# A change to a kernel

A Trainium2 kernel in raw Bass. Each change is traced through the code before it is run; then its result is given, and at the end why.

## The inputs

From the reference program:

~~~python
kernel_name = 'mk_gnn_resnorm_d2_gnn_r64_11d99d'
~~~

The reference program's inputs, by name, type and shape:

~~~text
x: float32 [50000, 256]
src: int32 [25000]
dst: int32 [25000]
edge_weight: float32 [25000]
node_vec: float32 [50000]
L0_gnn_W_mean: float32 [256, 256]
L0_gnn_b_mean: float32 [256]
L0_gnn_W_ego: float32 [256, 128]
L0_gnn_b_ego: float32 [128]
L0_gnn_W_nb: float32 [256, 128]
L0_gnn_b_nb: float32 [128]
L0_gnn_gate_weight: float32 []
L0_gnn_gate_bias: float32 []
L1_gnn_W1: float32 [4, 256, 256]
L1_gnn_b1: float32 [4, 256]
L1_gnn_W2: float32 [4, 256, 64]
L1_gnn_b2: float32 [4, 64]
L1_gnn_A1: float32 [4, 129, 129]
L1_gnn_ab1: float32 [4, 129]
L1_gnn_A2: float32 [4, 129, 1]
L1_gnn_ab2: float32 [4, 1]
~~~

## The kernel

This version passes the check below. Parts that the changes do not touch are left out, as marked.

~~~python
import numpy as np
import concourse.bass as bass
from concourse import mybir
from contextlib import ExitStack
F32, F32R, F16 = mybir.dt.float32, mybir.dt.float32r, mybir.dt.float16
BF16, I32 = mybir.dt.bfloat16, mybir.dt.int32
ALU, ACT = mybir.AluOpType, mybir.ActivationFunctionType
AX = mybir.AxisListType
P, D = 128, 256
HEADS, HID, FEAT = 4, 256, 64
ATT = 2 * FEAT + 1
EPS = 1e-5
HALF = 5
CHUNK = 4
class Steps:
    def __init__(self, eng, sem):
        self.eng, self.sem, self.base, self.n = eng, sem, 0, 0
    def done(self, ins):
        ins.then_inc(self.sem, 1)
        self.n += 1
    def wait(self, back=0):
        self.eng.wait_ge(self.sem, self.base + (self.n - back))
    def loop(self, n, body):
        first = self.base + self.n
        body(0)
        per = self.base + self.n - first
        if n > 1:
            with self.eng.Fori(1, n) as j:
                self.base, self.n = j * per + first, 0
                body(j)
                assert self.n == per
        self.base, self.n = first + n * per, 0
# ... lines 33 to 63 left out
def after(t, k):
    return not isinstance(t, int) or t >= k
def row1(ap):
    return ap.unsqueeze(0)
def build(nc, x, src, dst, edge_weight, node_vec, W_mean, b_mean, W_ego, b_ego, W_nb, b_nb, gate_weight,
          gate_bias, W1, b1, W2, b2, A1, ab1, A2, ab2, out):
    N, E = x.shape[0], src.shape[0]
    NT = N // P
    ITER = NT // (2 * HALF)
    assert ITER * 2 * HALF == NT
    EC, ER = E // P, E % P
    ET = EC + 1
# ... lines 76 to 78 left out
    with ExitStack() as ctx:
        def sb(n, s, d=F32):
            return ctx.enter_context(nc.sbuf_tensor(n, s, d))
        def sem(n):
            return ctx.enter_context(nc.semaphore(n))
        part = [ExitStack()]
        def tmp(n, s, d=F32):
            return part[0].enter_context(nc.sbuf_tensor(n, s, d))
        def give_back():
# ... lines 88 to 94 stand in the diff
        rec_mid = nc.dram_tensor("rec_mid", [P * ET, 4], F32).ap()
        edge_tab = nc.dram_tensor("edge_tab", [ET, P, 2 * D], F32).ap()
        DIG = 256
        ident = sb("ident", [P, P])
# ... lines 99 to 105 stand in the diff
        bias3 = sb("bias3", [3, NB], BF16)
        gwb = sb("gwb", [P, 2])
        w_node = sb("w_node", [P, 2, 384])
        w_nb = sb("w_nb", [P, 2, 384])
# ... lines 110 to 119 left out
        rec = sb("rec", [P, ET, 4])
        tmp_i = sb("tmp_i", [P, 2, ET], I32)
# ... lines 122 to 126 left out
        pad_neg = sb("pad_neg", [P, ET])
# ... lines 128 to 140 stand in the diff
        ones16 = sb("ones16", [P, P], F16)
# ... lines 142 to 149 stand in the diff
        in_sem = sem("inputs_loaded")
# ... lines 151 to 155 left out
        s_bias = sem("bias_parts")
# ... lines 157 to 163 stand in the diff
        pool_hop, dve_hop = sem("pool_hop"), sem("dve_hop")
        pc = [0]
        with nc.Block() as block:
            @block.sync
            def _(sp):
                n = [0]
                def load(dst_, src_):
                    sp.dma_start(dst_, src_).then_inc(in_sem, 16)
                    n[0] += 1
                sp.wait_ge(const_ready, 1)
# ... lines 174 to 207 left out
                sp.wait_ge(s_bias, 1)
                for k in range(3):
                    sp.dma_start(bias3[k:k + 1, :], bias_part[:, k, :]).then_inc(s_bias3, 16)
                sp.wait_ge(s_bias3, 48)
            loaded = pc[0]
            @block.gpsimd
            def _(pool):
# ... lines 215 to 220 left out
                hop.wait()
# ... lines 222 to 231 left out
                hop.wait()
# ... lines 233 to 236 left out
                hop.wait()
                pool.sem_inc(const_ready, 1)
            @block.scalar
# ... lines 240 to 252 stand in the diff
                v = nc.vector
                st = Steps(dve, dve1)
# ... lines 255 to 264 left out
                st.done(v.tensor_single_scalar(tmp_i[:, 1, :], tmp_i[:, 0, :], DIG - 1, ALU.bitwise_and))
                st.wait()
# ... lines 267 to 280 stand in the diff
                st.done(v.tensor_tensor(rest_down[:, :], rest16[:, :], ident[:, :], ALU.subtract))
                st.wait()
                st.done(v.scalar_tensor_tensor(out=rest_down[:, :], in0=ident[:, :], scalar=-float(BASE),
# ... lines 284 to 297 left out
                v.tensor_copy(bias_part[:, 2, :], bias_row[:, :]).then_inc(s_bias, 1)
# ... lines 299 to 305 stand in the diff
        stats = tmp("stats", [P, TEN, 6])
# ... lines 307 to 310 left out
        nb_s = tmp("nb_s", [P, TEN])
        x_in = [sem(f"x_in{s}") for s in range(2)]
        h_out = [sem(f"h_out{s}") for s in range(2)]
        o_out = [sem(f"o_out{s}") for s in range(2)]
        xt_ready, xt_copied, p_ready = sem("xt_ready"), sem("xt_copied"), sem("p_ready")
        a_done, h_done, s_done = sem("a_done"), sem("h_done"), sem("s_done")
        mv_done, var_ready, sd_ready, r_done, nb_ready, o_done = (sem(n) for n in (
            "mv_done", "var_ready", "sd_ready", "r_done", "nb_ready", "o_done"))
        x_main = x[0:P * NT].rearrange("(p t) d -> p t d", p=P)
        c_main = hc_tab[0:P * NT].rearrange("(p t) two d -> p t two d", p=P)
        h_main = hc_tab[0:P * NT].rearrange("(p t) two d -> p t two d", p=P)
# ... lines 322 to 328 stand in the diff
        first_at = tmp("first_at", [P, 2 * DIG])
# ... lines 330 to 332 left out
        sel_i = tmp("sel_i", [P, SR, 2, CHUNK], I32)
        idx1 = tmp("idx1", [P, SR, CHUNK], I32)
        rec_slot = tmp("rec_slot", [P, SR, CHUNK, 4])
# ... lines 336 to 342 stand in the diff
        slot_full = sem("slot_full")
        rec_out = [sem(f"rec_out{b}") for b in range(SR)]
        rec_in = sem("rec_in")
        CHUNKS_IN = [len(range(b, NCH, SR)) for b in range(SR)]
# ... lines 347 to 353 stand in the diff
        all_one = tmp("all_one", [P, ET])
        row_a = tmp("row_a", [P, ET])
        row_b = tmp("row_b", [P, ET])
        own_row = tmp("own_row", [P, 1])
# ... lines 358 to 380 stand in the diff
            return j - begin // TEN + w // TEN, w % TEN
# ... lines 382 to 400 left out
        with nc.Block() as block:
            @block.sync
            def _(sp):
                def load(j, s):
                    if later(j):
                        sp.wait_ge(a_done, j * TEN + (s + 1) * HALF - TEN)
                    sp.dma_start(X[s][:, :, :], x_main[:, bass.ds(j * TEN + s * HALF, HALF), :])\
# ... lines 408 to 422 stand in the diff
                    elif s == 0:
# ... lines 424 to 440 stand in the diff
                for s in range(2):
                    store_o(ITER - 2, s)
                    half(ITER - 1, s, False)
                for s in range(2):
                    store_o(ITER - 1, s)
                for s in range(2):
# ... lines 447 to 453 stand in the diff
                sp.wait_ge(o_out[0], 16 * ITER + 16)
            @block.gpsimd
            def _(pool):
# ... lines 457 to 479 stand in the diff
                            pool.wait_ge(rec_out[b], (n + k * CHUNKS_IN[b]) * 64)
                        pool.sem_inc(pool_hop, 1)
                        g.tensor_copy(rec_slot[:, b, :, :], source[:, bass.ds(c * CHUNK, CHUNK), :])\
                            .then_inc(slot_full, 1)
                    def place(c, b, n):
# ... lines 485 to 487 left out
                        for q in range(CHUNK):
                            g.indirect_dma_start(out=table,
                                                 out_offset=bass.IndirectOffsetOnAxis(idx1[:, b, q:q + 1], 0),
                                                 in_=rec_slot[:, b, q, :], in_offset=None).then_inc(rec_out[b], 16)
# ... lines 492 to 495 left out
                g.dma_start(rec2[:, :, :], rec_mid.rearrange("(p t) f -> p t f", p=P)).then_inc(rec_in, 16)
                pool.wait_ge(rec_in, 16)
                sort_pass(1, rec2, rec_tab)
                flat = rec_tab.rearrange("(p t) f -> p t f", p=P)
                g.dma_start(rec[:, :, :], flat).then_inc(rec_in, 16)
                with nc.allow_non_contiguous_dma(reason="one key for each partition"):
                    g.dma_start(edge_key[0:P - 1, 0:1], flat[1:P, 0, 0:1]).then_inc(rec_in, 16)
                    g.dma_start(edge_key[1:P, 1:2], flat[0:P - 1, ET - 1, 0:1]).then_inc(rec_in, 16)
                pool.wait_ge(c_zeroed, 16 * (NT // ZT + 2))
                pool.wait_ge(tab_ready, 1)
                def index(t, q, n):
                    if q % RS:
                        return
                    many = min(RS, ET - t) if isinstance(t, int) else RS
                    if after(t, 2 * RS):
                        for r in range(RS):
                            pool.wait_ge(cn_out[r], (n * 2 + q // RS - 1) * 16)
                    pool.sem_inc(pool_hop, 1)
                    g.tensor_copy(e_idx[:, q:q + many, :], idx_s[:, bass.ds(t, many), :]).then_inc(i_full, many)
                def fetch(t, q, n):
                    pool.wait_ge(i_full, t + 1)
                    if after(t, RS):
                        pool.wait_ge(acc_ready, t - (RS - 1))
                    pool.sem_inc(pool_hop, 1)
                    g.indirect_dma_start(out=xg[q % RS][:, :], out_offset=None, in_=x,
                                         in_offset=bass.IndirectOffsetOnAxis(e_idx[:, q, 0:1], 0))\
                        .then_inc(xg_in[q % RS], 16)
                def put(t, q, n):
                    pool.wait_ge(cn_ready, t + 1)
                    pool.sem_inc(pool_hop, 1)
                    g.indirect_dma_start(out=hc_halves, out_offset=bass.IndirectOffsetOnAxis(e_idx[:, q, 2:3], 0),
                                         in_=cn[q % RS][:, :], in_offset=None, bounds_check=last_half, oob_is_err=False)\
                        .then_inc(cn_out[q % RS], 16)
                ringed(pool, ET, 2 * RS, [(put, 10), (index, 0), (fetch, 0)])
                for q in range(RS):
                    pool.wait_ge(cn_out[q], SLOTS[q] * 16)
# ... lines 532 to 538 stand in the diff
            def _(act):
                a = nc.scalar
                def copy_x(t, i):
# ... lines 542 to 544 left out
                    a.activation(xT[i % XR][:, :], bank[0][:, 0:D], ACT.Copy).then_inc(xt_copied, 1)
# ... lines 546 to 557 left out
                def norm(t, half, i):
                    s, k = i // HALF, i % HALF
# ... lines 560 to 584 stand in the diff
                    if not isinstance(t, int) or 1 <= t <= ET:
                        main_part(t - 1, (k - 1) % RS, r * 2 + (k - 1) // RS)
                def side(j, i, part):
                    now = j * TEN + i if isinstance(j, int) else None
                    for k, begin in enumerate((SORT1, SORT2)):
                        if part == 1 + k or now is not None and begin <= now < begin + PAIRS:
                            select(k, *pairs(j, i, begin))
                    if part == 3 or now is not None and SUMS < now:
# ... lines 593 to 600 stand in the diff
                    if now == FIX + 3:
                        act.wait_ge(turned, ET + 1)
                        a.activation(accT[0][:, :], bank[5][:, 0:D], ACT.Copy).then_inc(turned_out, 1)
# ... lines 604 to 629 left out
            def _(dve):
                v = nc.vector
                st = Steps(dve, dve3)
                def first(t, i):
                    s, k = i // HALF, i % HALF
                    dve.wait_ge(p_ready, t + 1)
                    if after(t, TEN):
# ... lines 637 to 655 stand in the diff
                    for k in range(n):
                        ins = v.bn_aggr(mv[:, s * HALF + k, :], stats[:, s * HALF + k, :])
                    ins.then_inc(mv_done, 1)
# ... lines 659 to 668 left out
                def count_tile(t, q):
                    if after(t, 8):
                        dve.wait_ge(oh_used, t - 7)
                    for d in range(2):
                        ins = v.tensor_scalar(oh[:, q, d * DIG:(d + 1) * DIG], iota_d[:, :],
                                              dig[:, d, bass.ds(t, 1)], None, ALU.is_equal)
                    ins.then_inc(oh_ready, 1)
# ... lines 676 to 687 left out
                def second_digits():
                    dve.wait_ge(rec_in, 16)
# ... lines 690 to 732 left out
                def sort_step(k, begin, j, i, part):
                    now = j * TEN + i if isinstance(j, int) else None
# ... lines 735 to 747 left out
                key = rec[:, :, 0]
                def tables():
                    dve.wait_ge(rec_in, 64)
                    st.done(v.memset(all_one[:, :], 1.0))
                    st.done(v.memset(acc[RS - 1][:, :], 0.0))
                    st.done(v.memset(same[:, :], 0.0))
                    st.done(v.memset(idx_s[:, :, :], 0))
                    st.done(v.tensor_scalar(own_row[:, :], iota_p[:, :], 2.0, float(2 * N + 1), ALU.mult, ALU.add))
                    st.wait()
                    st.done(v.tensor_tensor(same[:, 1:ET], rec[:, 1:ET, 0], rec[:, 0:ET - 1, 0], ALU.is_equal))
                    st.done(v.tensor_tensor(goes_on[:, :], rec[:, 0, 0:1], edge_key[:, 1:2], ALU.is_equal))
                    st.done(v.tensor_tensor(ends[:, ET - 1:ET], rec[:, ET - 1, 0:1], edge_key[:, 0:1], ALU.not_equal))
                    st.done(v.tensor_scalar(pad_neg[:, :], key, float(N), None, ALU.is_ge))
                    st.done(v.tensor_copy(idx_s[:, :, 0], rec[:, :, 1]))
                    st.done(v.tensor_scalar(idx_s[:, :, 1], key, float(N - 1), None, ALU.min))
                    st.done(v.tensor_scalar(row_a[:, :], key, 2.0, 1.0, ALU.mult, ALU.add))
                    st.wait()
                    st.done(v.tensor_scalar(ends[:, 0:ET - 1], same[:, 1:ET], -1.0, 1.0, ALU.mult, ALU.add))
                    st.done(v.tensor_scalar(in_head[:, :], key, rec[:, 0, 0:1], goes_on[:, :], ALU.is_equal,
                                            ALU.mult))
# ... lines 768 to 793 left out
                    st.done(v.tensor_tensor(idx_s[:, :, 3], key, ends[:, :], ALU.add))
# ... lines 795 to 803 stand in the diff
                    dve.sem_inc(tab_ready, 1)
                def fix_rows():
                    st.done(v.tensor_tensor(fix_i[:, 1:2], head_n[:, 2:3], rec[:, 0, 0:1], ALU.add))
                    st.done(v.scalar_tensor_tensor(out=head_n[:, 3:4], in0=rec[:, 0, 0:1], scalar=2.0,
                                                   in1=head_n[:, 2:3], op0=ALU.mult, op1=ALU.add))
                    st.done(v.tensor_tensor_scan(count[:, :], same[:, :], all_one[:, :], 0.0, ALU.mult, ALU.add))
                    dve.wait_ge(first_turned, 1)
                    st.done(v.scalar_tensor_tensor(out=earlier_same[:, :], in0=bank[5][:, 0:P],
                                                   scalar=rec[:, ET - 1, 0:1], in1=below[:, :], op0=ALU.is_equal,
                                                   op1=ALU.mult))
                    st.wait()
                    st.done(v.tensor_scalar(fix_i[:, 0:1], head_n[:, 3:4], 1.0, None, ALU.add))
                    st.wait()
                    dve.sem_inc(mask_ready, 1)
                def fix_degree():
                    dve.wait_ge(carry_out, 1)
                    st.done(v.tensor_copy(deg_all[:, 0:1], bank[4][:, D:D + 1]))
# ... lines 821 to 825 left out
                    st.done(v.reciprocal(deg_all[:, 1:2], deg_all[:, 0:1]))
# ... lines 827 to 841 stand in the diff
                        dve.wait_ge(turned, t - (RS - 1))
                    if after(t, 1):
                        dve.wait_ge(acc_ready, t)
# ... lines 845 to 860 stand in the diff
                        for t, k, r in tiles24(j, i, CNT):
                            if not isinstance(t, int) or t < ET:
# ... lines 863 to 871 left out
                    if now == TABLES + 1:
# ... lines 873 to 879 stand in the diff
                def round_(j, part):
                    hround[0] = j
                    for i in range(TEN):
                        first(j * TEN + i, i)
# ... lines 884 to 907 left out
            def _(pe):
                t_ = nc.tensor
                def turn(t, i, jx):
# ... lines 911 to 917 left out
                    ins.then_inc(xt_ready, 1)
                def product(t, i):
# ... lines 920 to 927 left out
                    ins.then_inc(p_ready, 1)
                def count_tile(t, q):
                    pe.wait_ge(oh_ready, t + 1)
                    t_.matmul(bank[5][:, :], ones16[:, :], oh[:, q, :], start=isinstance(t, int) and t == 0,
                              stop=isinstance(t, int) and t == ET - 1, skip_group_check=True).then_inc(oh_used, 1)
# ... lines 933 to 941 left out
                def rest(k, s, w):
# ... lines 943 to 953 left out
                def sort_step(k, s, w, r):
                    if isinstance(s, int) and s == 0:
                        start_places(k)
                    else:
                        rest(k, s - 1, w - 1)
# ... lines 959 to 975 stand in the diff
                    if not isinstance(t, int) or t < ET:
                        turn_sum(t, k % RS)
                    if not isinstance(t, int) or 1 <= t <= ET:
                        product_sum(t - 1, (k - 1) % RS)
# ... lines 980 to 985 left out
                def turn_carry():
                    pe.wait_ge(carry_out, 1)
                    for c in range(2):
                        ins = t_.transpose(bank[5][:, c * P:(c + 1) * P], carry[:, c * P:(c + 1) * P], ident[:, :])
# ... lines 990 to 996 stand in the diff
                    ins.then_inc(prod_ready, 1)
                def side(j, i, part):
                    now = j * TEN + i if isinstance(j, int) else None
# ... lines 1000 to 1006 left out
                    if part == 3 or now is not None and SUMS < now:
                        for t, k, r in tiles24(j, i, SUMS, 1):
# ... lines 1009 to 1014 stand in the diff
                        {1: carries, 2: turn_carry, 4: product_carry}[now - FIX]()
# ... lines 1016 to 1025 left out
                product(NT, 0)
# ... lines 1027 to 1033 stand in the diff
        u_mv = [tmp(f"u_mv{s}", [P, 4, 2]) for s in range(2)]
# ... lines 1035 to 1047 left out
        base_ready = sem("base_ready")
# ... lines 1049 to 1055 stand in the diff
         cat_ready, f_turned, f_ready, a_ready, at_read, dots_done, sc_done, el_full) = (sem(n) for n in names)
        x_out = [sem(f"x_out{s}") for s in range(2)]
        f_out = [sem(f"f_out{s}") for s in range(2)]
        with nc.Block() as block:
            @block.gpsimd
            def _(pool):
                g = nc.gpsimd
                def fetch(u, s):
                    if after(u, 2):
                        pool.wait_ge(u_in[s], (u - s) * 32)
                        pool.wait_ge(u_sum, u - 1)
                    pool.sem_inc(pool_hop, 1)
                    g.tensor_copy(u_idx[:, s, :, :], idx_s[:, bass.ds(u * 2, 2), :]).then_inc(u_full, 1)
                    pool.wait_ge(u_full, u + 1)
                    pool.sem_inc(pool_hop, 1)
                    for b in range(2):
                        g.indirect_dma_start(out=u_hc[s][:, b, :], out_offset=None, in_=hc_rows,
                                             in_offset=bass.IndirectOffsetOnAxis(u_idx[:, s, b, 1:2], 0))\
                            .then_inc(u_in[s], 16)
                        g.indirect_dma_start(out=u_hc[s][:, 2 + b, :], out_offset=None, in_=hc_rows,
                                             in_offset=bass.IndirectOffsetOnAxis(u_idx[:, s, b, 0:1], 0))\
                            .then_inc(u_in[s], 16)
                def start_scores(u, s):
                    for b in range(2):
# ... lines 1080 to 1082 left out
                        g.tensor_copy(e_pool[:, b, 0:1], rec[:, bass.ds(u * 2 + b, 1), 2]).then_inc(el_full, 1)
# ... lines 1084 to 1107 left out
            def _(act):
# ... lines 1109 to 1112 left out
                def norm(u, s):
# ... lines 1114 to 1117 left out
                    for k in range(4):
                        a.activation(u_x[s][:, k, :], u_h[s][:, k, :], ACT.Identity, bias=u_nb[:, k:k + 1],
                                     scale=u_r[:, k:k + 1]).then_inc(v_x, 1)
                def high(u, s):
# ... lines 1122 to 1124 left out
                    for c in range(2):
                        a.activation(xh[:, c, :], bank[c][:, :], ACT.Copy).then_inc(t_high, 1)
# ... lines 1127 to 1132 left out
                def features(u, k):
# ... lines 1134 to 1136 left out
                    for h in range(2):
                        a.activation(catT[k][:, h, :, :], bank[4 + k][:, h * 2 * P:(h + 1) * 2 * P]
                                     .rearrange("p (b e) -> p b e", b=2), ACT.Identity,
                                     bias=b2c[:, 2 * k + h:2 * k + h + 1]).then_inc(cat_ready, 1)
# ... lines 1141 to 1148 left out
            def _(dve):
                v = nc.vector
                def stat(u, s):
                    dve.wait_ge(u_in[s], (u - s) * 32 + 64)
# ... lines 1153 to 1160 stand in the diff
                    dve.wait_ge(v_stat, u * 4 + 4)
# ... lines 1162 to 1166 left out
                def scale(u, s):
# ... lines 1168 to 1564 left out
~~~

## The check

Each version is built for the chip and then run in the instruction-level simulator with its race detector on. The run must end, and the outputs must be finite and agree with the reference within bounds. A version can fail by a data race, a semaphore race, a deadlock, NaN or inf, wrong values, a read of memory that it has not written, or a refusal by the build. The simulator fills memory that was never written with NaN and refuses most reads of bytes that still belong to an earlier tile.

## Change 1, to the kernel above

~~~diff
--- before.py
+++ after.py
@@ -88,7 +88,9 @@
             part[0].close()
             part[0] = ExitStack()
         bank = [ctx.enter_context(nc.psum_tensor(f"bank{i}", [P, 512], F32)) for i in range(8)]
-        hc_tab = nc.dram_tensor("hc_tab", [N + P, 2, D], F32).ap()
+        U = D + P
+        GATE, OMG = D, D + 1
+        hc_tab = nc.dram_tensor("hc_tab", [N + P, 2, U], F32).ap()
         hc_rows = hc_tab.rearrange("n two d -> n (two d)")
         hc_halves = hc_tab.rearrange("n two d -> (n two) d")
         rec_tab = nc.dram_tensor("rec_tab", [P * ET, 4], F32).ap()
@@ -99,7 +101,7 @@
         iota_d = sb("iota_d", [P, DIG], F16)
         iota_p = sb("iota_p", [P, 1])
         below = sb("below", [P, P])
-        zero_row = sb("zero_row", [P, D])
+        zero_row = sb("zero_row", [P, U])
         ones3 = sb("ones3", [3, P], BF16)
         NB = 512
         AB = HEADS * ATT
@@ -128,13 +130,11 @@
         head_n = sb("head_n", [P, 4])
         fix_i = sb("fix_i", [P, 4], I32)
         earlier_same = sb("earlier_same", [P, P])
-        gate_e = sb("gate_e", [P, ET, 2])
         score = sb("score", [P, ET, HEADS])
         wgt = sb("wgt", [P, ET, HEADS])
         e_idx = sb("e_idx", [P, 24, 4], I32)
         nv = sb("nv", [P, NT + 1])
-        gate_n = sb("gate_n", [P, NT + 1])
-        omg_n = sb("omg_n", [P, NT + 1])
+        gates = sb("gates", [P, NT + 1, 2])
         dig = sb("dig", [P, 2, ET])
         earlier16 = sb("earlier16", [P, P], F16)
         rest16 = sb("rest16", [P, P], F16)
@@ -142,8 +142,6 @@
         one_row = sb("one_row", [P, DIG])
         BASE = 1 << 15
         assert P * ET < BASE
-        nv_idx = sb("nv_idx", [P, ET], I32)
-        nv_mask = sb("nv_mask", [P, 4, ET])
         ident16 = sb("ident16", [P, P], F16)
         earlier_up = sb("earlier_up", [P, P], F16)
         rest_down = sb("rest_down", [P, P], F16)
@@ -157,7 +155,7 @@
         s_bias3 = sem("bias3_loaded")
         c_zeroed = sem("c_zeroed")
         ZT = 15
-        assert NT % (2 * ZT) == 0
+        assert NT % ZT == 0
         dve1 = sem("dve1")
         act1 = sem("act1")
         act_hop = sem("act_hop")
@@ -240,13 +238,13 @@
             def _(act):
                 st = Steps(act, act1)
                 act.wait_ge(in_sem, loaded)
-                st.done(nc.scalar.activation(gate_n[:, :], nv[:, :], ACT.Sigmoid, bias=gwb[:, 1:2], scale=gwb[:, 0:1]))
-                st.wait()
-                st.done(nc.scalar.activation(omg_n[:, :], gate_n[:, :], ACT.Copy, bias=1.0, scale=-1.0))
+                st.done(nc.scalar.activation(gates[:, :, 0], nv[:, :], ACT.Sigmoid, bias=gwb[:, 1:2], scale=gwb[:, 0:1]))
+                st.wait()
+                st.done(nc.scalar.activation(gates[:, :, 1], gates[:, :, 0], ACT.Copy, bias=1.0, scale=-1.0))
                 st.done(nc.scalar.activation(w1h[:, :, :], w1f[:, :, :], ACT.Copy))
                 rest = N - P * NT
                 act.dma_start(hc_tab[P * NT:N, 1, :], zero_row[0:rest, :]).then_inc(c_zeroed, 16)
-                act.dma_start(hc_tab[N:N + P, :, :], zero_row[:, :].unsqueeze(1).to_broadcast([P, 2, D]))\
+                act.dma_start(hc_tab[N:N + P, :, :], zero_row[:, :].unsqueeze(1).to_broadcast([P, 2, U]))\
                     .then_inc(c_zeroed, 16)
             @block.vector
             def _(dve):
@@ -267,14 +265,8 @@
                 st.done(v.tensor_copy(dig[:, 0, :], tmp_i[:, 1, :]))
                 st.wait()
                 st.done(v.tensor_single_scalar(tmp_i[:, 1, :], tmp_i[:, 0, :], 8, ALU.arith_shift_right))
-                st.done(v.tensor_single_scalar(nv_idx[:, :], tmp_i[:, 0, :], 2, ALU.arith_shift_right))
                 st.wait()
                 st.done(v.tensor_copy(dig[:, 1, :], tmp_i[:, 1, :]))
-                st.wait()
-                st.done(v.tensor_single_scalar(tmp_i[:, 1, :], tmp_i[:, 0, :], 3, ALU.bitwise_and))
-                st.wait()
-                for k in range(4):
-                    st.done(v.tensor_single_scalar(nv_mask[:, k, :], tmp_i[:, 1, :], k, ALU.is_equal))
                 st.done(v.tensor_copy(ident16[:, :], ident[:, :]))
                 st.done(v.scalar_tensor_tensor(out=earlier_up[:, :], in0=ident[:, :], scalar=float(BASE),
                                                in1=below[:, :], op0=ALU.mult, op1=ALU.add))
@@ -299,7 +291,7 @@
         give_back()
         TEN = 2 * HALF
         X = [tmp(f"X{s}", [P, HALF, D]) for s in range(2)]
-        H = [tmp(f"H{s}", [P, HALF, D]) for s in range(2)]
+        H = [tmp(f"H{s}", [P, HALF, D + 2]) for s in range(2)]
         O = [tmp(f"O{s}", [P, HALF, D]) for s in range(2)]
         XR = 5
         xT = [tmp(f"xT{b}", [P, D]) for b in range(XR)]
@@ -322,7 +314,6 @@
         o_main = out[0:P * NT].rearrange("(p t) d -> p t d", p=P)
         PAIRS = ET // 2
         rec2 = tmp("rec2", [P, ET, 4])
-        nv_got = tmp("nv_got", [P, ET, 4])
         oh = tmp("oh", [P, 8, 2 * DIG], F16)
         hist = tmp("hist", [P, 2 * DIG])
         scan = tmp("scan", [P, 2 * DIG])
@@ -336,7 +327,6 @@
         junk = tmp("junk", [P, 2, 2, DIG])
         first_low = tmp("first_low", [P, 2 * DIG])
         BANKS = ((4, 6), (5, 7))
-        nv_in, nv_step = sem("nv_in"), sem("nv_step")
         oh_ready, oh_used, first_ready, look_b = (sem(n) for n in "oh_ready oh_used first_ready look_b".split())
         pair_ready, look_a, sel_a, sel_b, conv_done, conv_shifted, idx_ready = (sem(n) for n in (
             "pair_ready look_a sel_a sel_b conv_done conv_shifted idx_ready").split())
@@ -347,7 +337,6 @@
         RS = 12
         SLOTS = [len(range(q, ET, RS)) for q in range(RS)]
         BIG = float(1 << 20)
-        share = tmp("share", [P, ET, 2])
         ends = tmp("ends", [P, ET])
         in_head = tmp("in_head", [P, ET])
         count = tmp("count", [P, ET])
@@ -358,23 +347,24 @@
         goes_on = tmp("goes_on", [P, 1])
         xg = [tmp(f"xg{q}", [P, D]) for q in range(RS)]
         acc = [tmp(f"acc{q}", [P, D]) for q in range(RS)]
-        cn = [tmp(f"cn{q}", [P, D]) for q in range(RS)]
+        cn = [tmp(f"cn{q}", [P, U]) for q in range(RS)]
         accT = [tmp(f"accT{b}", [P, D]) for b in range(2)]
         carry = tmp("carry", [P, D])
-        head_c = tmp("head_c", [P, D])
+        head_c = tmp("head_c", [P, U])
+        carry_c = tmp("carry_c", [P, U])
         deg_all = tmp("deg_all", [P, 2])
-        tab_ready, dve3, act3 = sem("tab_ready"), sem("dve3"), sem("act3")
+        tab_ready, dve3 = sem("tab_ready"), sem("dve3")
         i_full = sem("i_full")
         xg_in = [sem(f"xg_in{q}") for q in range(RS)]
         cn_out = [sem(f"cn_out{q}") for q in range(RS)]
-        acc_ready, turned, turned_out, prod_ready, main_ready, cn_ready = (sem(n) for n in (
-            "acc_ready", "turned", "turned_out", "prod_ready", "main_ready", "cn_ready"))
+        acc_ready, turned, turned_out, prod_ready, cn_ready = (sem(n) for n in (
+            "acc_ready", "turned", "turned_out", "prod_ready", "cn_ready"))
         first_turned, mask_ready, carry_ready, carry_out, head_in, fix_ready, fix_out = (sem(n) for n in (
             "first_turned", "mask_ready", "carry_ready", "carry_out", "head_in", "fix_ready", "fix_out"))
         LASTR = (ET - 1) % RS
         CNT, FIRST, SORT1, SORT2, TABLES, SUMS, FIX = 0, 83, 85, 189, 291, 293, 378
         AT = [0, 2, 4, 7, 9, 12, 14, 16, 19, 21]
-        SIDE_LAG = 5
+        TURNS, PRODS = (3, 4), (5, 6, 7)
         LOOPS = ((2, 8), (10, 18), (19, 28), (30, 37))
         def run(j, i, begin):
             w = i - begin % TEN
@@ -408,15 +398,15 @@
                         .then_inc(x_in[s], 16)
                 def store(j, s):
                     sp.wait_ge(h_done, j * TEN + (s + 1) * HALF)
-                    sp.dma_start(h_main[:, bass.ds(j * TEN + s * HALF, HALF), 0, :], H[s][:, :, :])\
+                    sp.dma_start(h_main[:, bass.ds(j * TEN + s * HALF, HALF), 0, 0:D + 2], H[s][:, :, :])\
                         .then_inc(h_out[s], 16)
                 def store_o(j, s):
                     sp.wait_ge(o_done, j * TEN + (s + 1) * HALF)
                     sp.dma_start(o_main[:, bass.ds(j * TEN + s * HALF, HALF), :], O[s][:, :, :])\
                         .then_inc(o_out[s], 16)
-                def clear(j, s):
-                    sp.dma_start(c_main[:, bass.ds((j * 2 + s) * ZT, ZT), 1, :],
-                                 zero_row[:, :].unsqueeze(1).to_broadcast([P, ZT, D])).then_inc(c_zeroed, 16)
+                def clear(j):
+                    sp.dma_start(c_main[:, bass.ds(j * ZT, ZT), 1, :],
+                                 zero_row[:, :].unsqueeze(1).to_broadcast([P, ZT, U])).then_inc(c_zeroed, 16)
                 def half(j, s, clears):
                     if not isinstance(j, int) or j < ITER - 1:
                         load(j + 1, s)
@@ -424,17 +414,17 @@
                         sp.wait_ge(a_done, NT - HALF)
                         sp.dma_start(X[0][:, 0, :], x[N - P:N]).then_inc(x_in[0], 16)
                     store(j, s)
-                    if clears:
-                        clear(j, s)
+                    if clears and s == 0:
+                        clear(j)
                 load(0, 0)
                 load(0, 1)
                 for s in range(2):
                     half(0, s, True)
-                with sp.Fori(1, NT // ZT // 2) as j:
+                with sp.Fori(1, NT // ZT) as j:
                     for s in range(2):
                         store_o(j - 1, s)
                         half(j, s, True)
-                with sp.Fori(NT // ZT // 2, ITER - 1) as j:
+                with sp.Fori(NT // ZT, ITER - 1) as j:
                     for s in range(2):
                         store_o(j - 1, s)
                         half(j, s, False)
@@ -447,7 +437,7 @@
                     sp.wait_ge(h_out[s], 16 * ITER)
                     sp.wait_ge(o_out[s], 16 * ITER)
                 sp.wait_ge(h_done, NT + 1)
-                sp.dma_start(hc_tab[N - P:N, 0, :], H[0][:, 0, :]).then_inc(h_out[0], 16)
+                sp.dma_start(hc_tab[N - P:N, 0, 0:D + 2], H[0][:, 0, :]).then_inc(h_out[0], 16)
                 sp.wait_ge(o_done, NT + 1)
                 sp.dma_start(out[N - P:N], O[0][:, 0, :]).then_inc(o_out[0], 16)
                 sp.wait_ge(h_out[0], 16 * ITER + 16)
@@ -457,23 +447,6 @@
                 g = nc.gpsimd
                 last = pool.to_reg(N - 1)
                 last_half = pool.to_reg(2 * (N + P) - 1)
-                last_four = pool.to_reg(N // 4 - 1)
-                hop = Steps(pool, nv_step)
-                hop.done(g.memset(nv_got[:, :, :], 0.0))
-                hop.wait()
-                for t in range(ET):
-                    g.indirect_dma_start(
-                        out=nv_got[:, t, :], out_offset=None, in_=node_vec.rearrange("(n four) -> n four", four=4),
-                        in_offset=bass.IndirectOffsetOnAxis(nv_idx[:, t:t + 1], 0),
-                        bounds_check=last_four, oob_is_err=False).then_inc(nv_in, 16)
-                pool.wait_ge(nv_in, 16 * ET)
-                hop.done(g.tensor_tensor(nv_got[:, :, :], nv_got[:, :, :],
-                                         nv_mask[:, :, :].rearrange("p k t -> p t k"), ALU.mult))
-                hop.wait()
-                hop.done(g.tensor_tensor(nv_got[:, :, 0:2], nv_got[:, :, 0:2], nv_got[:, :, 2:4], ALU.add))
-                hop.wait()
-                hop.done(g.tensor_tensor(rec[:, :, 3], nv_got[:, :, 0], nv_got[:, :, 1], ALU.add))
-                hop.wait()
                 def sort_pass(k, source, table):
                     def fill(c, b, n):
                         if k or after(c, SR):
@@ -532,7 +505,7 @@
                 g.dma_start(head_c[:, :], hc_tab[N:N + P, 1, :]).then_inc(head_in, 16)
                 pool.wait_ge(fix_ready, 1)
                 g.indirect_dma_start(out=hc_halves, out_offset=bass.IndirectOffsetOnAxis(fix_i[:, 0:1], 0),
-                                     in_=carry[:, :], in_offset=None, bounds_check=last_half, oob_is_err=False)\
+                                     in_=carry_c[:, :], in_offset=None, bounds_check=last_half, oob_is_err=False)\
                     .then_inc(fix_out, 16)
                 pool.wait_ge(fix_out, 16)
             @block.scalar
@@ -560,25 +533,19 @@
                     act.wait_ge(nb_ready, half + 1)
                     if after(t, TEN) and k == 0:
                         act.wait_ge(o_out[s], (half - s) * 8)
-                    a.activation(O[s][:, k, :], H[s][:, k, :], ACT.Identity, bias=nb_s[:, i:i + 1],
+                    a.activation(O[s][:, k, :], H[s][:, k, 0:D], ACT.Identity, bias=nb_s[:, i:i + 1],
                                  scale=r_s[:, i:i + 1]).then_inc(o_done, 1)
-                def gates():
-                    act.wait_ge(rec_in, 64)
-                    a.activation(gate_e[:, :, 1], rec[:, :, 3], ACT.Sigmoid, bias=gwb[:, 1:2], scale=gwb[:, 0:1])\
-                        .then_inc(act3, 1)
-                    act.wait_ge(act3, 1)
-                    a.activation(gate_e[:, :, 0], gate_e[:, :, 1], ACT.Copy, bias=1.0, scale=-1.0).then_inc(act3, 1)
                 def copy_sum(t, q):
                     act.wait_ge(turned, t + 1)
                     if after(t, 2):
                         act.wait_ge(prod_ready, t - 1)
-                    a.activation(accT[q % 2][:, :], bank[3][:, 0:D], ACT.Copy).then_inc(turned_out, 1)
+                    a.activation(accT[q % 2][:, :], bank[TURNS[q % 2]][:, 0:D], ACT.Copy).then_inc(turned_out, 1)
                 def main_part(t, q, n):
                     act.wait_ge(prod_ready, t + 1)
                     if after(t, RS):
                         act.wait_ge(cn_out[q], n * 16)
-                    a.activation(cn[q][:, :], bank[4 + q % 4][:, 0:D], ACT.Copy, scale=share[:, bass.ds(t, 1), 0])\
-                        .then_inc(main_ready, 1)
+                    a.activation(cn[q][:, :], bank[PRODS[q % 3]][:, 0:U], ACT.Copy, scale=row_b[:, bass.ds(t, 1)])\
+                        .then_inc(cn_ready, 1)
                 def sums(t, k, r):
                     if not isinstance(t, int) or t < ET:
                         copy_sum(t, k % RS)
@@ -593,8 +560,6 @@
                         for t, k, r in tiles24(j, i, SUMS, 1):
                             if not isinstance(t, int) or t <= ET:
                                 sums(t, k, r)
-                    if now == TABLES + 1:
-                        gates()
                     if now == FIX + 1:
                         act.wait_ge(carry_ready, 1)
                         a.activation(carry[:, :], bank[4][:, 0:D], ACT.Copy).then_inc(carry_out, 1)
@@ -637,19 +602,22 @@
                         dve.wait_ge(o_done, t - (TEN - 1))
                         if k == 0:
                             dve.wait_ge(h_out[s], (t - i) // TEN * 16 if isinstance(t, int) else hround[0] * 16)
-                    v.scalar_tensor_tensor(out=H[s][:, k, :], in0=bank[1 + i % 2][:, 0:D],
-                                           scalar=omg_n[:, bass.ds(t, 1)], in1=X[s][:, k, :], op0=ALU.mult,
+                    if k == 0:
+                        many = HALF if not isinstance(t, int) or t < NT else 1
+                        v.tensor_copy(H[s][:, 0:many, D:D + 2], gates[:, bass.ds(t, many), :])
+                    v.scalar_tensor_tensor(out=H[s][:, k, 0:D], in0=bank[1 + i % 2][:, 0:D],
+                                           scalar=gates[:, bass.ds(t, 1), 1], in1=X[s][:, k, :], op0=ALU.mult,
                                            op1=ALU.add).then_inc(a_done, 1)
                 def add(t, i):
                     s, k = i // HALF, i % HALF
                     dve.wait_ge(a_done, t + 1)
-                    v.scalar_tensor_tensor(out=H[s][:, k, :], in0=bank[1 + i % 2][:, D:2 * D],
-                                           scalar=gate_n[:, bass.ds(t, 1)], in1=H[s][:, k, :], op0=ALU.mult,
+                    v.scalar_tensor_tensor(out=H[s][:, k, 0:D], in0=bank[1 + i % 2][:, D:2 * D],
+                                           scalar=gates[:, bass.ds(t, 1), 0], in1=H[s][:, k, 0:D], op0=ALU.mult,
                                            op1=ALU.add).then_inc(h_done, 1)
                 def stat(t, i):
                     s, k = i // HALF, i % HALF
                     dve.wait_ge(h_done, t + 1)
-                    v.bn_stats(stats[:, i, :], H[s][:, k, :]).then_inc(s_done, 1)
+                    v.bn_stats(stats[:, i, :], H[s][:, k, 0:D]).then_inc(s_done, 1)
                 def variances(t_end, half, s, n):
                     dve.wait_ge(s_done, t_end)
                     dve.sem_inc(dve_hop, 1)
@@ -795,9 +763,6 @@
                     st.wait()
                     dve.sem_inc(tab_ready, 1)
                 def shares():
-                    dve.wait_ge(act3, 2)
-                    st.done(v.tensor_tensor(share[:, :, 0], gate_e[:, :, 0], row_b[:, :], ALU.mult))
-                    st.done(v.tensor_tensor(share[:, :, 1], gate_e[:, :, 1], row_b[:, :], ALU.mult))
                     st.done(v.tensor_scalar(head_n[:, 2:3], head_n[:, 1:2], -BIG, BIG, ALU.mult, ALU.add))
                     st.done(v.tensor_scalar(pad_neg[:, :], pad_neg[:, :], -1e30, None, ALU.mult))
                     st.wait()
@@ -827,15 +792,9 @@
                 def fix_sum():
                     dve.wait_ge(head_in, 16)
                     dve.wait_ge(prod_ready, ET + 1)
-                    st.done(v.scalar_tensor_tensor(out=head_c[:, :], in0=bank[6][:, 0:D], scalar=gate_e[:, 0, 0:1],
-                                                   in1=head_c[:, :], op0=ALU.mult, op1=ALU.add))
-                    st.wait()
-                    st.done(v.scalar_tensor_tensor(out=head_c[:, P:D], in0=bank[6][:, D:D + P],
-                                                   scalar=gate_e[:, 0, 1:2], in1=head_c[:, P:D], op0=ALU.mult,
-                                                   op1=ALU.add))
-                    st.wait()
-                    dve.wait_ge(turned, ET + 1)
-                    v.tensor_scalar(carry[:, :], head_c[:, :], deg_all[:, 1:2], None, ALU.mult).then_inc(fix_ready, 1)
+                    st.done(v.tensor_tensor(head_c[:, :], bank[6][:, 0:U], head_c[:, :], ALU.add))
+                    st.wait()
+                    v.tensor_scalar(carry_c[:, :], head_c[:, :], deg_all[:, 1:2], None, ALU.mult).then_inc(fix_ready, 1)
                 def run_sum(t, q, n):
                     dve.wait_ge(xg_in[q], n * 16 + 16)
                     if after(t, RS):
@@ -845,16 +804,6 @@
                     v.scalar_tensor_tensor(out=acc[q][:, :], in0=acc[(q - 1) % RS][:, :],
                                            scalar=same[:, bass.ds(t, 1)], in1=xg[q][:, :], op0=ALU.mult,
                                            op1=ALU.add).then_inc(acc_ready, 1)
-                def side_part(t, q):
-                    dve.wait_ge(main_ready, t + 1)
-                    v.scalar_tensor_tensor(out=cn[q][:, P:D], in0=bank[4 + q % 4][:, D:D + P],
-                                           scalar=share[:, bass.ds(t, 1), 1], in1=cn[q][:, P:D], op0=ALU.mult,
-                                           op1=ALU.add).then_inc(cn_ready, 1)
-                def sums(t, k, r):
-                    if not isinstance(t, int) or SIDE_LAG <= t < ET + SIDE_LAG:
-                        side_part(t - SIDE_LAG, (k - SIDE_LAG) % RS)
-                    if not isinstance(t, int) or t < ET:
-                        run_sum(t, k % RS, r * 2 + k // RS)
                 def side(j, i, part):
                     now = j * TEN + i if isinstance(j, int) else None
                     if part == 0 or now is not None and now < FIRST:
@@ -873,7 +822,8 @@
                         shares()
                     if part == 3 or now is not None and SUMS <= now:
                         for t, k, r in tiles24(j, i, SUMS):
-                            sums(t, k, r)
+                            if not isinstance(t, int) or t < ET:
+                                run_sum(t, k % RS, r * 2 + k // RS)
                     if now is not None and now - FIX in (0, 2, 5):
                         {0: fix_rows, 2: fix_degree, 5: fix_sum}[now - FIX]()
                 hround = [0]
@@ -959,17 +909,18 @@
                     look(k, s, w)
                 def turn_sum(t, q):
                     pe.wait_ge(acc_ready, t + 1)
-                    if after(t, 1):
-                        pe.wait_ge(turned_out, t)
+                    if after(t, 2):
+                        pe.wait_ge(turned_out, t - 1)
                     for c in range(2):
-                        ins = t_.transpose(bank[3][:, c * P:(c + 1) * P], acc[q][:, c * P:(c + 1) * P], ident[:, :])
+                        ins = t_.transpose(bank[TURNS[q % 2]][:, c * P:(c + 1) * P], acc[q][:, c * P:(c + 1) * P],
+                                           ident[:, :])
                     ins.then_inc(turned, 1)
                 def product_sum(t, q):
                     pe.wait_ge(turned_out, t + 1)
-                    if after(t, 4):
-                        pe.wait_ge(cn_ready, t - 3)
+                    if after(t, 3):
+                        pe.wait_ge(cn_ready, t - 2)
                     for c in range(2):
-                        ins = t_.matmul(bank[4 + q % 4][:, 0:384], accT[q % 2][:, c * P:(c + 1) * P], w_nb[:, c, :],
+                        ins = t_.matmul(bank[PRODS[q % 3]][:, 0:U], accT[q % 2][:, c * P:(c + 1) * P], w_nb[:, c, :],
                                         start=c == 0, stop=c == 1)
                     ins.then_inc(prod_ready, 1)
                 def sums(t, k, r):
@@ -990,7 +941,6 @@
                     ins.then_inc(turned, 1)
                 def product_carry():
                     pe.wait_ge(turned_out, ET + 1)
-                    pe.wait_ge(cn_ready, ET)
                     for c in range(2):
                         ins = t_.matmul(bank[6][:, 0:384], accT[0][:, c * P:(c + 1) * P], w_nb[:, c, :],
                                         start=c == 0, stop=c == 1)
@@ -1009,6 +959,7 @@
                             if not isinstance(t, int) or t <= ET:
                                 sums(t, k, r)
                     if now == FIX:
+                        pe.wait_ge(cn_ready, ET)
                         t_.transpose(bank[5][:, 0:P], rec[:, 0, 0:1].to_broadcast([P, P]), ident[:, :])\
                             .then_inc(first_turned, 1)
                     if now is not None and now - FIX in (1, 2, 4):
@@ -1027,7 +978,7 @@
         give_back()
         US = ET // 2
         u_idx = tmp("u_idx", [P, 2, 2, 4], I32)
-        u_hc = [tmp(f"u_hc{s}", [P, 4, 2 * D]) for s in range(2)]
+        u_hc = [tmp(f"u_hc{s}", [P, 4, 2 * U]) for s in range(2)]
         u_h = [tmp(f"u_h{s}", [P, 4, D]) for s in range(2)]
         u_x = [tmp(f"u_x{s}", [P, 4, D]) for s in range(2)]
         u_st = tmp("u_st", [P, 4, 6])
@@ -1049,7 +1000,7 @@
         d_slot = tmp("d_slot", [P, 2, HEADS])
         u_full = sem("u_full")
         u_in = [sem(f"u_in{s}") for s in range(2)]
-        u_sum = sem("u_sum")
+        u_mean, u_sum = sem("u_mean"), sem("u_sum")
         names = ("v_stat v_mv v_var v_sd v_r v_nb v_x t_ready t_high t_low w1_ready act_hid dve_hid w2_ready "
                  "cat_ready f_turned f_ready a_ready at_read dots_done sc_done el_full").split()
         (v_stat, v_mv, v_var, v_sd, v_r, v_nb, v_x, t_ready, t_high, t_low, w1_ready, act_hid, dve_hid, w2_ready,
@@ -1153,8 +1104,17 @@
                     if after(u, 2):
                         dve.wait_ge(v_x, u * 4 - 4)
                     dve.sem_inc(dve_hop, 1)
-                    v.tensor_tensor(u_h[s][:, :, :], u_hc[s][:, :, 0:D], u_hc[s][:, :, D:2 * D], ALU.add)\
-                        .then_inc(u_sum, 1)
+                    for k in range(4):
+                        ins = v.scalar_tensor_tensor(out=u_h[s][:, k, :], in0=u_hc[s][:, k, U:U + D],
+                                                     scalar=u_hc[s][:, k, OMG:OMG + 1], in1=u_hc[s][:, k, 0:D],
+                                                     op0=ALU.mult, op1=ALU.add)
+                    ins.then_inc(u_mean, 1)
+                    dve.wait_ge(u_mean, u + 1)
+                    for k in range(4):
+                        ins = v.scalar_tensor_tensor(out=u_h[s][:, k, P:D], in0=u_hc[s][:, k, U + D:2 * U],
+                                                     scalar=u_hc[s][:, k, GATE:GATE + 1], in1=u_h[s][:, k, P:D],
+                                                     op0=ALU.mult, op1=ALU.add)
+                    ins.then_inc(u_sum, 1)
                     dve.wait_ge(u_sum, u + 1)
                     for k in range(4):
                         v.bn_stats(u_st[:, k, :], u_h[s][:, k, :]).then_inc(v_stat, 1)
~~~

### Trace

1. The hunks in order:
   - `U = D + P` = 384. `hc_tab` goes from [N+P, 2, 256] to [N+P, 2, 384]; `GATE, OMG` name columns 256 and 257.
   - `zero_row` widens to U. `gate_e`, `nv_idx`, `nv_mask`, `gate_n`, `omg_n` go; `gates` [P, NT+1, 2] comes.
   - The clears become one of 15 tiles for each `j`.
   - `H` gets two more columns, and its stores write `0:D + 2`.
   - The node-value gather into `rec[:, :, 3]`, with `nv_got`, `nv_in`, `nv_step`, goes.
   - `cn` and `head_c` widen to U; `carry_c` comes; `share`, `act3`, `main_ready`, `SIDE_LAG`, `side_part` go.
   - Turned sums use banks 3 and 4, products use banks 5, 6, 7. `cn_ready` moves to ScalarE.
   - `fix_sum` is ungated. The phase after it gathers rows of 2U and applies both gates, with `u_mean` between.

2. Arithmetic. Before, the contribution was `(1-g)*B[0:D]`, with `g*B[D:D+P]` added on columns P:D. `gates[:, :, 0]` is the sigmoid and `gates[:, :, 1]` is one minus it, so H columns 256 and 257 match `GATE` and `OMG`. The first new operation computes `U:U+D` times OMG plus h. The second adds `U+D:2*U`, 128 columns, times GATE into `P:D`. The old gate index came from `tmp_i[:, 0, :]`, the value split into sort digits. The new gate travels with the destination row. Factoring it out of sums over one key is linear, and the formula agrees.

3. Who writes the gate columns of H? In `first`, at k == 0, `tensor_copy` writes five rows. Round 0 has no earlier reader. In later rounds the old store is finished first, by `dve.wait_ge(h_out[s], ...)`. For t = NT, `many` is 1, and `gates[:, NT]` exists in the NT+1 columns. The store waits for `h_done` from a later VectorE operation on the same queue, which the Trainium skill calls strict FIFO. The intervening `dve.wait_ge(a_done, t + 1)` waits for an operation issued after the copy. Normalisation and statistics now take `0:D`, so the tail does not enter them.

4. Clears. The old loop made 2 * NT/(2*15) clears, and the new one makes NT/15. Trip 0 issues `clear(0)`, the loop runs 1 to NT//ZT - 1, and the last clear ends at tile NT. Two more come from ScalarE. `16 * (NT // ZT + 2)` is still exact. With LOOPS reaching round 37 and ITER = NT/10 > 38, NT is at least 390; at 390 there are 26 clears, the last in round 25, and `TABLES` = 291 is in round 29. The clears wait only for stores of earlier rounds. No cycle arises.

5. Transposes. Tile 0 uses bank 3, tile 1 bank 4, tile 2 bank 3 again. For tile 2, `pe.wait_ge(turned_out, t - 1)` requires 1, the copy of tile 0. RS = 12 is even, so q%2 equals t%2 through the wrap. `accT` is protected by `prod_ready >= t - 1`. Bank 4 also served the sort, but `acc_ready` follows gathers that start only after both sort passes. That reuse closes.

6. Products. Tiles 0, 1, 2 use banks 5, 6, 7; tile 3 returns to 5 and waits `cn_ready >= 1`. Tile 12 has q = 0 and t%3 = 0, so the wrap agrees. `main_part` reads all 384 columns before raising `cn_ready`; VectorE no longer reads these tiles' products. ScalarE does copy(t), then main(t-1); TensorE does turn(t), then product(t-1). Product(t-1) needs main(t-4), already ahead. Buffer `cn[q]` at tile 12 waits for put(0), which the pool issues at its eleventh step. No circular wait is found.

7. Can ScalarE read `row_b` too early? `tables` and its final `st.wait()` precede `run_sum` on VectorE, and that chain reaches `prod_ready` through `acc_ready`, `turned`, `turned_out`. The removed `act3` wait covered only `gate_e`. This closes.

8. The fix phase. At FIX, TensorE now waits `cn_ready >= ET` before writing bank 5, so all ordinary products have been read. That wait also covers later use of banks 4 and 6, which replaces the one deleted from `product_carry`. The final `sums` trip is t = ET; it issues main(ET-1). `fix_sum` adds one PSUM operand of 384 columns to `head_c`, which `head_in` covers. `carry_c` is separate from `carry`, so the deleted `turned` wait protected a write that is gone. `deg_all` was recorded through `st`, whose later wait covers it. Its increment to `fix_ready` precedes the indirect write from `carry_c`.

9. Removal of the writer of `rec[:, :, 3]`. `sort_pass(0, ...)` still copies all four columns through `rec_slot`. Does anything else initialise column 3? The initialisation lines of the first block are left out. No printed arithmetic reads column 3 any more. This cannot be decided either way here.

10. The widened row. Half 0 stores only columns 0 to 257, while columns 258 to 383 of an ordinary node have no printed writer. The gather `in_=hc_rows` takes 768 columns, so it copies 126 unwritten values for each row. Do these values reach arithmetic? The operands are `0:D`, `GATE`, `OMG`, `U:U + D` and `U + D:2 * U`; none includes 258 to 383. NaN fill would remain as unused payload in `u_hc`. Strictly the gather does read unwritten DRAM, so a check applied to DMA payload would catch it; the Trainium skill does not say how that is judged. This is the sharpest risk.

11. Late-phase ordering. The first group ends in `u_mean`, and VectorE waits for it before reading `u_h` again. That wait is required, since the Trainium skill, in "VectorE: DVE Perf Modes", warns that the pipeline drain does not make same-engine read-after-write safe. The second group ends in `u_sum`, then `bn_stats` waits. The pool also waits `u_sum` before refilling `u_hc`, after both groups.

12. Space and legality. Added in the middle phase: 512 + 80 + 6144 + 512 + 1536 = 8784 bytes per partition. Removed are 28*ET bytes of kept tables and 24*ET of temporaries. Near ET = 196 (FIRST = 83 bounds it by about 200), that is 10192, so the phase shrinks. The phase that holds `u_hc` gains 512 + 8192 and loses about 5488; its total cannot be formed. Products of 384 fp32 columns fit one 512-column bank. No printed operand breaks an engine rule.

13. Weighing. Bank rotation, counters, gate algebra and the fix chain close. The riskiest new access is the wide gather through `hc_rows`; its unwritten columns are kept out of computation by the slices `0:D` and `OMG`. The hidden initialisation of `rec` column 3 comes next. The forecast is a narrow pass, with an unwritten-memory failure the main alternative.

Verdict before the run: it passes the check (chance of passing: 56 in 100).

### Result

The version produced NaN or inf.

~~~text
NonfiniteError: hc_tab has 16128 nan elements, 16.40625% of the runs that the gather moves
~~~

## Trying a fix

Step 10 found this fault. The gap is 384 - 258 = 126 columns of half 0; 128 gathered rows give the message's 16128 elements, and 126/768 is its 16.40625%. A repair can write those columns for every node, the remainder rows included, before the gather.

~~~diff
--- before.py
+++ after.py
@@ -245,4 +245,5 @@
                 rest = N - P * NT
                 act.dma_start(hc_tab[P * NT:N, 1, :], zero_row[0:rest, :]).then_inc(c_zeroed, 16)
+                act.dma_start(hc_tab[P * NT:N, 0, D + 2:U], zero_row[0:rest, D + 2:U]).then_inc(c_zeroed, 16)
                 act.dma_start(hc_tab[N:N + P, :, :], zero_row[:, :].unsqueeze(1).to_broadcast([P, 2, U]))\
                     .then_inc(c_zeroed, 16)
@@ -408,4 +409,7 @@
                     sp.dma_start(c_main[:, bass.ds(j * ZT, ZT), 1, :],
                                  zero_row[:, :].unsqueeze(1).to_broadcast([P, ZT, U])).then_inc(c_zeroed, 16)
+                    sp.dma_start(c_main[:, bass.ds(j * ZT, ZT), 0, D + 2:U],
+                                 zero_row[:, D + 2:U].unsqueeze(1).to_broadcast([P, ZT, U - D - 2]))\
+                        .then_inc(c_zeroed, 16)
                 def half(j, s, clears):
                     if not isinstance(j, int) or j < ITER - 1:
@@ -475,5 +479,5 @@
                     g.dma_start(edge_key[0:P - 1, 0:1], flat[1:P, 0, 0:1]).then_inc(rec_in, 16)
                     g.dma_start(edge_key[1:P, 1:2], flat[0:P - 1, ET - 1, 0:1]).then_inc(rec_in, 16)
-                pool.wait_ge(c_zeroed, 16 * (NT // ZT + 2))
+                pool.wait_ge(c_zeroed, 16 * (2 * (NT // ZT) + 3))
                 pool.wait_ge(tab_ready, 1)
                 def index(t, q, n):
~~~

The added writes cover columns 258 to 383 of every ordinary row and touch neither the H store nor half 1. The count becomes two transfers for each clear plus three from ScalarE, and the pool waits for all of them before the wide gather. No memory is added. The remaining risks are a left-out user of `c_zeroed` and wrong values that the NaN stop hid; a pass is clearly likelier. Chance of passing: 85 in 100.

The patched version passed the check.

The run confirms that the checker accepts the table once these columns are written; the patched version was not run on a chip. The patch cures the unwritten read and keeps the whole change. It writes zeros that no printed arithmetic reads, so by the printed code it changes no computed value. Its cost is one more transfer in each `clear(j)`, which now issues two, and one more from ScalarE. Another place to mend, which was not run, is the existing clears of half 1: with a `zero_row` of 510 columns, each `clear(j)` and ScalarE's clear of the remainder rows could cover columns 258 to 767 of the whole row in one transfer and leave the count alone. That the three hunks are each needed was not tested.

## Why change 1 failed

The check fails a version for a read of memory that it has not written, and the message applies this to the elements that a gather moves, whether or not arithmetic uses them. Before the change a half row had D columns and the `H` store wrote all of them, so no gap existed.

In the failing code the printed arithmetic on the gathered rows reads only `0:D`, `GATE`, `OMG`, `U:U + D` and `U + D:2 * U`. By the printed code a chip would carry harmless payload; lines 1168 to 1564 are left out.

The trace in hindsight. Step 10 found the place and the right numbers, then asked "Do these values reach arithmetic?", and step 13 made that the deciding test: "unwritten columns are kept out of computation". Step 10 did add that "a check applied to DMA payload would catch it", but left the question open; the forecast of a narrow pass then leaned on the check judging operands of compute instructions only. The printed check says that reading unwritten memory fails a version. The gather through `hc_rows` is itself such a read, certain on every schedule. The store's `0:D + 2` beside a table of width U, with the gather of whole rows, was enough to forecast a failure.

Step 13 also named `rec` column 3, whose initial writer is left out, as the next risk. The patched version keeps the same removal and passes, so that suspicion is not borne out in the simulator. Step 4 says that the clears wait only for stores of earlier rounds. That is too narrow: `clear(j)` is issued after `store(j, 0)`, which waits for `h_done` of the same round. This has no part in the failure.

To carry over. When a DRAM row is widened and gathered whole, check that some write covers every column of every gathered row, padding included. Under this checker the gather already counts as the read, even if no compute operand touches the padding.
